# A change to a kernel

A Trainium2 kernel in Tile for eight cores. Each change is traced through the code before it is run; then its result is given, and at the end why.

## The inputs

From the reference program:

~~~python
kernel_name = 'mk_decoder_preln_d1_seqx_r8_a9c4f9'
~~~

The reference program's inputs, by name, type and shape, before any split over the cores:

~~~text
x: bfloat16 [32, 100, 256]
ctx_512: bfloat16 [32, 1444, 64]
L0_attn_Wq: bfloat16 [256, 256]
L0_attn_bq: bfloat16 [256]
L0_attn_Wk: bfloat16 [256, 256]
L0_attn_bk: bfloat16 [256]
L0_attn_Wv: bfloat16 [256, 256]
L0_attn_bv: bfloat16 [256]
L0_attn_Wg: bfloat16 [256, 256]
L0_attn_bg: bfloat16 [256]
L0_attn_Wo: bfloat16 [256, 256]
L0_attn_bo: bfloat16 [256]
L0_attn_gn_w: bfloat16 [256]
L0_attn_gn_b: bfloat16 [256]
L0_attn_decay: bfloat16 [16]
L0_xattn_Wq: bfloat16 [2048, 256]
L0_xattn_w_kc_q: bfloat16 [16, 128, 192]
L0_xattn_w_kc_kv: bfloat16 [16, 128, 64]
L0_xattn_W_qr: bfloat16 [16, 192, 64]
L0_xattn_W_kr: bfloat16 [16, 64, 64]
L0_xattn_Wo: bfloat16 [256, 2048]
L0_ffn_w1: bfloat16 [704, 256]
L0_ffn_w2: bfloat16 [704, 256]
L0_ffn_w3: bfloat16 [256, 704]
~~~

## The kernel

This version passes the check below.

~~~python
import numpy as np
import ml_dtypes
import concourse.bass as bass
import concourse.tile as tile
from concourse import mybir
BF = mybir.dt.bfloat16
F32 = mybir.dt.float32
ALU = mybir.AluOpType
AF = mybir.ActivationFunctionType
AX = mybir.AxisListType
N_CORES = 8
B, S, E, H, HD = 4, 100, 256, 16, 16
K, DQ, R, DC, L = 128, 192, 64, 64, 1444
FH, FC, FP = 704, 6, 88
LT, LMAIN, LTAIL = 12, 11, 36
PM, P1, P2, P3, PS, PW = 0, 256, 432, 608, 800, 808
NCH = 14
LN_EPS = 1e-5
FFN_EPS = 1e-8
def input_shard_spec():
    ax = ("core_a", "core_b", "hbm")
    return {
        "x": (ax, None, None),
        "ctx_512": (ax, None, None),
        "L0_xattn_Wo": (None, ax),
        "L0_xattn_w_kc_kv": (ax, None, None),
        "L0_ffn_w1": (ax, None),
        "L0_ffn_w2": (ax, None),
        "L0_ffn_w3": (ax, None),
    }
def _rope_tables(length, dim):
    inv = (1.0 / 10000.0 ** (np.arange(0, dim, 2, dtype=np.float32) / np.float32(dim))).astype(np.float32)
    f = np.arange(length, dtype=np.float32)[:, None] * inv[None, :]
    return np.repeat(np.sin(f), 2, axis=-1), np.repeat(np.cos(f), 2, axis=-1)
def _bf(a):
    return np.ascontiguousarray(a).astype(ml_dtypes.bfloat16)
def _constants():
    c = {}
    d = np.arange(S)[None, :] - np.arange(S)[:, None]
    dm = np.zeros((128, 2 * S), np.float32)
    dm[:S] = np.stack([np.maximum(d, 0), (d >= 0).astype(np.float32)], 1).reshape(S, 2 * S)
    c["c1"] = _bf(np.concatenate([np.eye(128, dtype=np.float32), dm], 1))
    sin, cos = _rope_tables(S, DQ)
    q = 3 * (np.arange(128)[:, None] % 64) + np.arange(6)[None, :] % 3
    far = (q + 96) % DQ
    cq = cos[:, q]
    sq = np.where((q < 96)[None], sin[:, far], -sin[:, far])
    qt = np.stack([cq, sq], 0).transpose(2, 0, 3, 1)
    sin, cos = _rope_tables(L, DC)
    sg = np.concatenate([-sin[:, :32], sin[:, 32:]], -1)
    kt = np.zeros((128, 2, LT, DC), np.float32)
    for n, t in enumerate((cos, sg)):
        kt[:, n, :LMAIN] = t[: 128 * LMAIN].reshape(128, LMAIN, DC)
        kt[:LTAIL, n, LMAIN] = t[128 * LMAIN:]
    c["c2"] = _bf(np.concatenate([qt.reshape(128, -1), kt.reshape(128, -1)], 1))
    return c
def kernel(tc, ins, outs):
    nc = tc.nc
    V, G, A, T, SY = nc.vector, nc.gpsimd, nc.scalar, nc.tensor, nc.sync
    out = outs[0]
    consts = {k: nc.inline_tensor(v, name="tab_" + k) for k, v in _constants().items()}
    import contextlib
    st = contextlib.ExitStack()
    with st:
        wp = st.enter_context(tc.sbuf_pool(name="wp", bufs=1))
        wk = st.enter_context(tc.sbuf_pool(name="wk", bufs=2))
        w1p = st.enter_context(tc.sbuf_pool(name="w1p", bufs=1))
        ms = st.enter_context(tc.psum_pool(name="ms", bufs=2))
        sc = st.enter_context(tc.psum_pool(name="sc", bufs=2))
        avp = st.enter_context(tc.psum_pool(name="avp", bufs=1))
        st.enter_context(tc.block(schedule_with_timeline_sim=True))
        rot = [0]
        spread = [True]
        def psum(shape, dt=F32):
            n = int(np.prod(shape[1:]))
            rot[0] += 1
            if spread[0] and rot[0] % 2:
                t = sc.tile([128, 1024 if dt == F32 else 2048], dt, name="s", tag="s")
            else:
                t = ms.tile([128, 512 if dt == F32 else 1024], dt, name="mt", tag="mt")
            ap = t[0:shape[0], 0:n]
            if len(shape) == 3:
                ap = ap.rearrange("p (a b) -> p a b", a=shape[1])
            return ap
        def nat(key, t, sl):
            SY.dma_start(out=t[sl] if sl is not None else t[:], in_=ins["L0_attn_" + key][:, :].rearrange("(k p) n -> p k n", p=128))
        xt = wp.tile([S, B, E], BF, name="xt")
        SY.dma_start(out=xt[:, 0, :], in_=ins["x"][0])
        c1 = wp.tile([128, 128 + 2 * S], BF, name="c1")
        A.dma_start(out=c1[:], in_=consts["c1"][:, :])
        wqn = wp.tile([128, 2, E], BF, name="wqn")
        wkn = wp.tile([128, 2, E], BF, name="wkn")
        brow = wp.tile([128, 7, E], BF, name="brow")
        dec = wp.tile([S, H], BF, name="dec")
        wvg = wp.tile([128, 2, 2 * E], BF, name="wvg")
        nat("Wq", wqn, None)
        A.dma_start(out=wkn[:], in_=ins["L0_attn_Wk"][:, :].rearrange("(k p) n -> p k n", p=128))
        nat("Wv", wvg, (slice(None), slice(None), slice(0, E)))
        nat("Wg", wvg, (slice(None), slice(None), slice(E, 2 * E)))
        SY.dma_start(out=xt[:, 1:, :], in_=ins["x"][1:].rearrange("b s e -> s b e"))
        for n, key in enumerate(("bq", "bk", "bv", "bg", "bo", "gn_w", "gn_b")):
            if n == 2:
                A.dma_start(out=dec[:], in_=ins["L0_attn_decay"][None, :].to_broadcast([S, H]))
            A.dma_start(out=brow[:, n, :], in_=ins["L0_attn_" + key][None, :].to_broadcast([128, E]))
        wkq = wp.tile([128, 8, 2, DQ], BF, name="wkq", tag="t6")
        wxq = wp.tile([128, 8, 2, E], BF, name="wxq", tag="t8")
        wkqv = ins["L0_xattn_w_kc_q"][:, :, :].rearrange("(g t) (p s) q -> (t p) g (s q)", t=2, s=2)
        wxqv = ins["L0_xattn_Wq"][:, :].rearrange("(g p s) n -> p g (s n)", g=8, s=2)
        for hh in range(2):
            SY.dma_start(out=wkq[:, 4 * hh:4 * hh + 4].rearrange("p g s n -> p g (s n)"), in_=wkqv[:, 4 * hh:4 * hh + 4])
            SY.dma_start(out=wxq[:, 4 * hh:4 * hh + 4].rearrange("p g s n -> p g (s n)"), in_=wxqv[:, 4 * hh:4 * hh + 4])
        won = wp.tile([128, 2, E], BF, name="won")
        nat("Wo", won, None)
        wqc = wp.tile([128, 8, 3, 64], BF, name="wqc")
        SY.dma_start(out=wqc[:].rearrange("p g t r -> p g (t r)"), in_=ins["L0_xattn_W_qr"][:, :, :].rearrange("(g t) (p s) r -> (t p) g (s r)", t=2, s=3))
        mhalf = wp.tile([128, H], F32, name="mhalf")
        G.memset(mhalf[:], -0.5)
        ctn = wp.tile([128, B, LT, DC], BF, name="ctn")
        G.memset(ctn[:, :, LMAIN, :], 0.0)
        c2 = wp.tile([128, 12 * S + 2 * LT * DC], BF, name="c2")
        SY.dma_start(out=c2[:], in_=consts["c2"][:, :])
        SY.dma_start(out=ctn[:, 0:1, 0:LMAIN, :], in_=ins["ctx_512"][0:1, 0:128 * LMAIN, :].rearrange("b (p c) d -> p b c d", p=128))
        SY.dma_start(out=ctn[0:LTAIL, :, LMAIN, :], in_=ins["ctx_512"][:, 128 * LMAIN:, :].rearrange("b p d -> p b d"))
        wkrn = wp.tile([128, 8, 128], BF, name="wkrn")
        G.memset(wkrn[:].bitcast(F32), 0.0)
        wkr = ins["L0_xattn_W_kr"][:, :, :].rearrange("(p t) d r -> t d p r", t=2)
        SY.dma_start(out=wkrn[0:64, :, 0:64], in_=wkr[0])
        SY.dma_start(out=wkrn[64:128, :, 64:128], in_=wkr[1])
        SY.dma_start(out=ctn[:, 1:, 0:LMAIN, :], in_=ins["ctx_512"][1:, 0:128 * LMAIN, :].rearrange("b (p c) d -> p b c d", p=128))
        wxo = wp.tile([128, 2, 256], BF, name="wxo")
        SY.dma_start(out=wxo[:], in_=ins["L0_xattn_Wo"][:, :].rearrange("(k p) n -> p k n", p=128))
        wkv = wp.tile([128, 2, DC], BF, name="wkv")
        SY.dma_start(out=wkv[:], in_=ins["L0_xattn_w_kc_kv"][:, :, :].rearrange("h k d -> k h d"))
        w12n = wp.tile([FP, 2, E], BF, name="w12n")
        SY.dma_start(out=w12n[:, 0, :], in_=ins["L0_ffn_w1"][:, :])
        SY.dma_start(out=w12n[:, 1, :], in_=ins["L0_ffn_w2"][:, :])
        w3n = wp.tile([32, FH], BF, name="w3n")
        SY.dma_start(out=w3n[:], in_=ins["L0_ffn_w3"][:, :])
        ident = c1[:, 0:128]
        dtab = c1[0:S, 128:128 + 2 * S].rearrange("p (a b) -> p a b", a=2)
        qtab = c2[:, 0:12 * S].rearrange("p (u c s) -> p u c s", u=2, c=6)
        ktab = c2[:, 12 * S:].rearrange("p (u c d) -> p u c d", u=2, c=LT)
        onesf = wp.tile([128, 128], F32, name="onesf")
        x1 = wp.tile([S, B, E], F32, name="x1")
        v1 = [wp.tile([S, H, HD + 1], BF, name="v1_%d" % b) for b in range(B)]
        G.memset(v1[0][:, :, HD:], 1.0)
        qz = [wp.tile([128, 2, 8, S], BF, name="qz%d" % b) for b in range(B)]
        wpad = wp.tile([128, 2, 2, 16, 32], BF, name="wpad")
        bpad = wp.tile([128, 2, 16, 32], BF, name="bpad", tag="t2")
        bcol = wp.tile([128, 8], F32, name="bcol")
        dmat = wp.tile([S, H, S], BF, name="dmat")
        darg = wp.tile([S, H, S], F32, name="darg", tag="t10")
        V.memset(wpad[:, :, :, :, 16:32].bitcast(F32), 0.0)
        def prep_r():
            for n, w in enumerate((wqn, wkn)):
                V.tensor_scalar(out=wpad[:, n, :, :, 0:16], in0=w[:].rearrange("p k (h d) -> p k h d", d=16),
                                scalar1=0.25 if n == 0 else 1.0, scalar2=None, op0=ALU.mult)
        def prep_b():
            V.memset(bpad[:, :, :, 16:32].bitcast(F32), 0.0)
            for n in range(2):
                V.tensor_scalar(out=bpad[:, n, :, 0:16], in0=brow[:, n, :].rearrange("p (h d) -> p h d", d=16),
                                scalar1=0.25 if n == 0 else 1.0, scalar2=None, op0=ALU.mult)
            bt = psum([128, 8, 128], BF)
            for n in range(2):
                for c in range(4):
                    T.transpose(bt[:, n * 4 + c, :], bpad[:, n, 4 * c:4 * c + 4, :].rearrange("p h d -> p (h d)"), ident)
            V.tensor_copy(out=bcol[:], in_=bt[:, :, 0])
        def prep_d():
            decv = dec[:].rearrange("p (c i) -> p i c", c=4)
            for i in range(4):
                (G if i % 2 else V).tensor_tensor(out=darg[:, 4 * i:4 * i + 4], in0=dtab[:, 0:1, :].to_broadcast([S, 4, S]),
                                in1=decv[:, i, :].unsqueeze(2).to_broadcast([S, 4, S]), op=ALU.mult)
            A.activation(out=dmat[:], in_=darg[:], func=AF.Exp)
        def prep_e():
            V.tensor_tensor(out=dmat[:], in0=dmat[:], in1=dtab[:, 1:2, :].to_broadcast([S, H, S]), op=ALU.mult)
        def evac(eng, out, in_):
            if eng is A:
                A.copy(out=out, in_=in_)
            else:
                eng.tensor_copy(out=out, in_=in_)
        def layernorm(src, dst, kind, mid=None):
            stt = wk.tile([S, 6], F32, name="st6" + kind)
            V.bn_stats(out=stt[:], in_=src)
            mv = wk.tile([S, 2], F32, name="mv" + kind)
            V.bn_aggr(out=mv[:], in_=stt[:])
            rs = wk.tile([S, 2], F32, name="rs" + kind)
            V.tensor_scalar(out=rs[:, 0:1], in0=mv[:, 1:2], scalar1=LN_EPS, scalar2=None, op0=ALU.add)
            G.tensor_tensor(out=rs[:, 1:2], in0=rs[:, 0:1], in1=mhalf[0:S, 0:1], op=ALU.pow)
            if mid is not None:
                mid()
            yield 2
            V.tensor_scalar(out=dst, in0=src, scalar1=mv[:, 0:1], scalar2=rs[:, 1:2], op0=ALU.subtract, op1=ALU.mult)
            yield 2
        def transpose_tok(src, dst, eng):
            p = psum([128, 2, S], BF)
            for k in range(2):
                T.transpose(p[:, k, :], src[:, k * 128:(k + 1) * 128], ident[0:S, 0:S])
            evac(eng, dst[:], p)
        wa = wp.tile([128, 2, 8, 3, 128], BF, name="wa", tag="t12")
        def prep_a():
            for g in range(8):
                ps = [psum([128, 2, DQ]) for _ in range(2)]
                for s_ in range(2):
                    for k in range(2):
                        for t in range(2):
                            T.matmul(ps[t][:, k, :], wxq[64 * t:64 * t + 64, g, s_, k * 128:(k + 1) * 128],
                                     wkq[64 * t:64 * t + 64, g, s_, :], start=(s_ == 0 and k == 0), stop=(s_ == 1), skip_group_check=True)
                for t in range(2):
                    A.copy(out=wa[:, :, g, :, 64 * t:64 * t + 64], in_=ps[t].rearrange("p k (q s) -> p k s q", s=3))
                yield 1
        def rsqrt(y, v, tmp):
            I32 = mybir.dt.int32
            V.tensor_scalar(out=tmp.bitcast(I32), in0=v.bitcast(I32), scalar1=1, scalar2=None, op0=ALU.logical_shift_right)
            V.tensor_scalar(out=y.bitcast(I32), in0=tmp.bitcast(I32), scalar1=-1, scalar2=0x5f3759df, op0=ALU.mult, op1=ALU.add)
            V.tensor_scalar(out=v, in0=v, scalar1=-0.5, scalar2=None, op0=ALU.mult)
            for _ in range(2):
                V.tensor_tensor(out=tmp, in0=y, in1=y, op=ALU.mult)
                V.tensor_tensor(out=tmp, in0=tmp, in1=v, op=ALU.mult)
                V.scalar_tensor_tensor(out=y, in0=tmp, scalar=1.5, in1=y, op0=ALU.add, op1=ALU.mult)
        wkrT = wp.tile([128, 8, 128], BF, name="wkrT")
        wqb = wp.tile([128, 2, 8, 3, 128], BF, name="wqb")
        def prep_z():
            G.memset(wqb[0:64, :, :, :, 64:128].bitcast(F32), 0.0)
            G.memset(wqb[64:128, :, :, :, 0:64].bitcast(F32), 0.0)
        def prep_q(t, parts):
            o = 64 * t
            if 0 in parts:
                V.tensor_copy(out=wqb[o:o + 64, 0, :, :, o:o + 64], in_=wqc[o:o + 64])
            if 1 in parts:
                for hf in range(2):
                    d0, s0 = o + 32 * hf, o + 32 * (1 - hf)
                    G.tensor_copy(out=wqb[d0:d0 + 32, 1, :, :, o:o + 64], in_=wqc[s0:s0 + 32])
        def prep_w():
            p = psum([128, 8, 128], BF)
            for i in range(8):
                T.transpose(p[:, i, :], wkrn[:, i, :], ident)
            V.tensor_copy(out=wkrT[:], in_=p)
        gat = wp.tile([128, 8, PW], BF, name="gat")
        tqt = wp.tile([128, 2 * 2 * 768 + 6 * E], BF, name="tq", tag="t10")
        tq12 = tqt[:, 0:3072].rearrange("p (w k f) -> p w k f", w=2, k=2)
        tq3 = tqt[:, 3072:].rearrange("p (c e) -> p c e", c=6)
        def prep_shared():
            pay = wp.tile([128, PW], BF, name="pay", tag="t2")
            G.memset(pay[:].bitcast(F32), 0.0)
            p = psum([128, 2, E], BF)
            for t in range(2):
                for k in range(2):
                    T.transpose(p[:, t, k * 128:(k + 1) * 128], wxo[:, k, t * 128:(t + 1) * 128], ident)
            woT = wp.tile([128, 2, E], BF, name="woT")
            V.tensor_copy(out=woT[:], in_=p)
            yield 1
            p = psum([128, E])
            for t in range(2):
                T.matmul(p[64 * t:64 * t + 64, :], wkv[:, t, :], woT[:, t, :], start=True, stop=True)
            V.tensor_copy(out=pay[:, PM:PM + E], in_=p)
            yield 1
            p = psum([128, 4, FP], BF)
            for n in range(2):
                for k in range(2):
                    T.transpose(p[:, 2 * n + k, :], w12n[:, n, k * 128:(k + 1) * 128], ident[0:FP, 0:FP])
            V.tensor_copy(out=pay[:, P1:P1 + 4 * FP], in_=p.rearrange("p a b -> p (a b)"))
            yield 1
            p = psum([128, 6, 32], BF)
            for c in range(6):
                w = min(128, FH - 128 * c)
                T.transpose(p[0:w, c, :], w3n[:, 128 * c:128 * c + w], ident[0:32, 0:32])
            p3 = pay[:, P3:P3 + 192].rearrange("p (c e) -> p c e", c=6)
            V.tensor_copy(out=p3[:, 0:5, :], in_=p[:, 0:5, :])
            V.tensor_copy(out=p3[0:64, 5, :], in_=p[0:64, 5, :])
            psf = pay[:, PS:PS + 6].bitcast(F32)
            V.tensor_reduce(out=psf[0:FP, 0:2], in_=w12n[:], axis=AX.X, op=ALU.add, apply_absolute_value=True)
            V.tensor_reduce(out=psf[0:32, 2:3], in_=w3n[:], axis=AX.X, op=ALU.add, apply_absolute_value=True)
            G.memset(onesf[:], 1.0)
            G.memset(tq12[:, :, :, FH:], 0.0)
            with tc.collective(replica_groups=[list(range(8))], shared_outs=[gat[:]], sems=1) as cc:
                cc.remote_dma_broadcast_einops(gat[:].bitcast(mybir.dt.int32), pay[:].bitcast(mybir.dt.int32), remote_sem=cc.sems[0], repeat="R p f -> S p R f")
                cc.wait_inc(cc.sems[0], 16, acquire=[gat[:]])
            yield 1
        def prep_ffn():
            gs = wp.tile([128, 3], F32, name="gs")
            V.tensor_reduce(out=gs[:], in_=gat[:, :, PS:PS + 6].bitcast(F32).rearrange("p r n -> p n r"), axis=AX.X, op=ALU.add)
            p = psum([128, 3])
            yield 1
            T.matmul(p, onesf[:], gs[:], start=True, stop=True)
            thr = wp.tile([128, 2, 3], F32, name="thr")
            V.tensor_scalar(out=thr[:, 0, :], in0=p, scalar1=1.0 / (FH * E), scalar2=FFN_EPS, op0=ALU.mult, op1=ALU.add)
            V.tensor_scalar(out=thr[:, 1, :], in0=thr[:, 0, :], scalar1=-0.5, scalar2=None, op0=ALU.mult)
            V.tensor_scalar(out=thr[:, 0, :], in0=thr[:, 0, :], scalar1=0.5, scalar2=None, op0=ALU.mult)
            for n in range(3):
                if n < 2:
                    src = gat[:, :, P1 + 176 * n:P1 + 176 * n + 176].rearrange("p r (k f) -> p k r f", k=2)
                    dst = tq12[:, n, :, 0:FH].rearrange("p k (r f) -> p k r f", r=8)
                else:
                    src = gat[:, :, P3:P3 + 192].rearrange("p r (c e) -> p c r e", c=6)
                    dst = tq3.rearrange("p c (r e) -> p c r e", r=8)
                for i in range(src.shape[1]):
                    V.tensor_scalar(out=dst[:, i], in0=src[:, i], scalar1=thr[:, 0, n:n + 1], scalar2=None, op0=ALU.is_gt)
                    if i % 2:
                        V.tensor_scalar(out=src[:, i], in0=src[:, i], scalar1=thr[:, 1, n:n + 1], scalar2=None, op0=ALU.is_lt)
                        G.tensor_tensor(out=dst[:, i], in0=src[:, i], in1=dst[:, i], op=ALU.subtract)
                    else:
                        V.scalar_tensor_tensor(out=dst[:, i], in0=src[:, i], scalar=thr[:, 1, n:n + 1], in1=dst[:, i], op0=ALU.is_lt, op1=ALU.subtract)
                    yield 1
        def retention(b, eng, mid=None):
            pre = b < 2
            xn = wk.tile([S, E], BF, name="xnr")
            yield from layernorm(xt[:, b, :], xn[:], "r", mid)
            xnT = wk.tile([128, 2, S], BF, name="xnTr")
            transpose_tok(xn, xnT, V)
            yield 2
            qk = wk.tile([128, 2, 4, S], BF, name="qk")
            for t in range(2):
                p = psum([128, 4, S])
                for c in range(4):
                    for k in range(2):
                        T.matmul(p[:, c, :], wpad[:, t, k, 4 * c:4 * c + 4, :].rearrange("p h d -> p (h d)"), xnT[:, k, :], start=(k == 0), stop=(k == 1))
                V.tensor_tensor(out=qk[:, t], in0=p, in1=bcol[:, t * 4:t * 4 + 4].unsqueeze(2).to_broadcast([128, 4, S]), op=ALU.add)
            yield 2
            rd = wk.tile([S, H, S], BF, name="rd")
            def scores(i):
                pr = psum([S, 4, S])
                for c in range(4):
                    T.matmul(pr[:, c, :], qk[32 * i:32 * i + 32, 1, c, :], qk[32 * i:32 * i + 32, 0, c, :], start=True, stop=True)
                return pr
            def decayed(i, pr):
                V.tensor_tensor(out=rd[:, 4 * i:4 * i + 4, :], in0=pr, in1=dmat[:, 4 * i:4 * i + 4, :], op=ALU.mult)
            prs = [scores(0), scores(1)]
            if b == 0:
                prep_e()
            decayed(0, prs[0])
            decayed(1, prs[1])
            yield 1
            p = psum([S, 2, E])
            for k in range(2):
                T.matmul(p.rearrange("p a b -> p (a b)"), xnT[:, k, :], wvg[:, k, :], start=(k == 0), stop=(k == 1))
            z = wk.tile([S, E], F32, name="z")
            V.tensor_tensor(out=z[:], in0=p[:, 1, :], in1=brow[0:S, 3, :], op=ALU.add)
            V.tensor_tensor(out=v1[b][:, :, 0:HD], in0=p[:, 0, :].rearrange("p (h d) -> p h d", d=HD),
                            in1=brow[0:S, 2, :].rearrange("p (h d) -> p h d", d=HD), op=ALU.add)
            yield 1
            prs = [scores(2), scores(3)]
            decayed(2, prs[0])
            decayed(3, prs[1])
            th = wk.tile([S, E], F32, name="th")
            A.activation(out=th[:], in_=z[:], func=AF.Tanh, scale=0.5)
            G.tensor_tensor(out=x1[:, b, :], in0=xt[:, b, :], in1=brow[0:S, 4, :], op=ALU.add)
            yield 2
            sl = wk.tile([S, E], BF, name="sl")
            V.scalar_tensor_tensor(out=sl[:], in0=th[:], scalar=1.0, in1=z[:], op0=ALU.add, op1=ALU.mult)
            gwb = wk.tile([S, 2, E], BF, name="gwb")
            for u in range(2):
                G.tensor_tensor(out=gwb[:, u, :], in0=sl[:], in1=brow[0:S, 5 + u, :], op=ALU.mult)
            if b == 1:
                yield 1
            pa = psum([S, H, HD + 1])
            for h in range(H):
                c, i = divmod(h, 4)
                T.matmul(pa[:, h, :], rd[:, 4 * i + c, :], v1[b][:, h, :], start=True, stop=True)
            a = w1p.tile([S, H, HD + 1], F32, name="a")
            evac(eng, a[:], pa)
            av = a[:, :, 0:HD]
            sm = wk.tile([S, 8, H], F32, name="sm")
            rsb = wk.tile([S, H], BF, name="rsb")
            sq = w1p.tile([S, H, HD], F32, name="sq")
            if pre:
                A.activation(out=sq[:], in_=av, func=AF.Square)
            else:
                G.tensor_tensor(out=sq[:], in0=av, in1=av, op=ALU.mult)
            V.tensor_reduce(out=sm[:, 0, :], in_=av, axis=AX.X, op=ALU.add)
            V.tensor_tensor(out=sm[:, 3, :], in0=a[:, :, HD], in1=a[:, :, HD], op=ALU.mult)
            V.tensor_scalar(out=sm[:, 0, :], in0=sm[:, 0, :], scalar1=1.0 / HD, scalar2=None, op0=ALU.mult)
            V.tensor_scalar(out=sm[:, 3, :], in0=sm[:, 3, :], scalar1=1.0, scalar2=LN_EPS, op0=ALU.max, op1=ALU.mult)
            V.tensor_tensor(out=sm[:, 2, :], in0=sm[:, 0, :], in1=sm[:, 0, :], op=ALU.mult)
            t1 = w1p.tile([S, H, HD], BF, name="t1")
            t1f = t1[:].rearrange("p h d -> p (h d)")
            V.tensor_tensor(out=t1[:], in0=av, in1=sm[:, 0, :].unsqueeze(2).to_broadcast([S, H, HD]), op=ALU.subtract)
            V.tensor_tensor(out=sm[:, 3, :], in0=sm[:, 3, :], in1=sm[:, 2, :], op=ALU.subtract)
            yield 2
            V.tensor_reduce(out=sm[:, 1, :], in_=sq[:], axis=AX.X, op=ALU.add)
            V.scalar_tensor_tensor(out=sm[:, 4, :], in0=sm[:, 1, :], scalar=1.0 / HD, in1=sm[:, 3, :], op0=ALU.mult, op1=ALU.add)
            if b == 0:
                rsqrt(sm[:, 5, :], sm[:, 4, :], sm[:, 6, :])
            else:
                G.tensor_tensor(out=sm[:, 5, :], in0=sm[:, 4, :], in1=mhalf[0:S, :], op=ALU.pow)
            yield 4
            V.tensor_tensor(out=t1f, in0=t1f, in1=gwb[:, 0, :], op=ALU.mult)
            V.tensor_copy(out=rsb[:], in_=sm[:, 5, :])
            V.tensor_tensor(out=t1[:], in0=t1[:], in1=rsb[:].unsqueeze(2).to_broadcast([S, H, HD]), op=ALU.mult)
            gg = wk.tile([S, E], BF, name="gg")
            V.tensor_tensor(out=gg[:], in0=t1f, in1=gwb[:, 1, :], op=ALU.add)
            yield 3
            ggT = wk.tile([128, 2, S], BF, name="ggT")
            transpose_tok(gg, ggT, eng)
            yield 2
            po = psum([S, E])
            for k in range(2):
                T.matmul(po, ggT[:, k, :], won[:, k, :], start=(k == 0), stop=(k == 1))
            V.scalar_tensor_tensor(out=x1[:, b, :], in0=po, scalar=0.5, in1=x1[:, b, :], op0=ALU.mult, op1=ALU.add)
            yield 1
        def queries(b, eng, mid=None):
            xn = w1p.tile([S, E], BF, name="xnq")
            yield from layernorm(x1[:, b, :], xn[:], "q", mid)
            xnT = w1p.tile([128, 2, S], BF, name="xnTq")
            transpose_tok(xn, xnT, eng)
            yield 2
            uv = w1p.tile([128, 2, 24, S], BF, name="uv")
            for m in range(6):
                p = psum([128, 4, S])
                for j in range(4):
                    g, c = divmod(4 * m + j, 3)
                    for k in range(2):
                        T.matmul(p[:, j, :], wa[:, k, g, c, :], xnT[:, k, :], start=(k == 0), stop=(k == 1))
                src = p
                if eng is A:
                    qb = wk.tile([128, 4, S], BF, name="qb")
                    A.copy(out=qb[:], in_=p)
                    src = qb[:]
                o = m % 3
                for u in range(2):
                    V.tensor_tensor(out=uv[:, u, 4 * m:4 * m + 4, :], in0=src, in1=qtab[:, u, o:o + 4, :], op=ALU.mult)
                yield 1
            qr = wk.tile([128, 2, 4, S], BF, name="qr")
            for m in range(2):
                p = psum([128, 4, S])
                for j in range(4):
                    g = 4 * m + j
                    for u in range(2):
                        for c in range(3):
                            T.matmul(p[:, j, :], wqb[:, u, g, c, :], uv[:, u, 3 * g + c, :], start=(u == 0 and c == 0), stop=(u == 1 and c == 2))
                evac(eng, qr[:, m], p)
                yield 1
            for m in range(2):
                p = psum([128, 4, S])
                for j in range(4):
                    T.matmul(p[:, j, :], wkrT[:, 4 * m + j, :], qr[:, m, j, :], start=True, stop=True)
                for t in range(2):
                    h = slice(64 * t, 64 * t + 64)
                    evac(eng if t else V, qz[b][h, t, 4 * m:4 * m + 4, :], p[h])
                yield 1
        kvr = wp.tile([128, B, LT, DC + 1], BF, name="kvr")
        kvT = wp.tile([128, B, LT, 128], BF, name="kvT")
        def prep_k():
            for b in range(B):
                for t in range(2):
                    G.memset(qz[b][64 * (1 - t):64 * (1 - t) + 64, t].bitcast(F32), 0.0)
            G.memset(kvr[:, :, 0:LMAIN, DC:], 1.0)
            G.memset(kvr[:, :, LMAIN, DC:], 0.0)
            G.memset(kvr[0:LTAIL, :, LMAIN, DC:], 1.0)
            for b in range(1, B):
                G.memset(v1[b][:, :, HD:], 1.0)
        def context(b, eng):
            t1 = w1p.tile([128, LT, DC], BF, name="kt1")
            t2 = w1p.tile([128, LT, DC], BF, name="kt2")
            eng.tensor_tensor(out=t1[:], in0=ctn[:, b], in1=ktab[:, 0], op=ALU.mult)
            if b:
                yield 1
            eng.tensor_tensor(out=t2[:, :, 0:32], in0=ctn[:, b, :, 32:64], in1=ktab[:, 1, :, 0:32], op=ALU.mult)
            eng.tensor_tensor(out=t2[:, :, 32:64], in0=ctn[:, b, :, 0:32], in1=ktab[:, 1, :, 32:64], op=ALU.mult)
            yield 1
            kd = w1p.tile([128, LT, 2, DC], BF, name="kd")
            eng.tensor_tensor(out=kd[:, :, 0, :], in0=t1[:], in1=t2[:], op=ALU.add)
            if b:
                yield 1
            eng.tensor_copy(out=kd[:, :, 1, :], in_=kd[:, :, 0, :])
            eng.tensor_copy(out=kvr[:, b, :, 0:DC], in_=kd[:, :, 0, :])
            yield 3
            for g in range(2):
                p = psum([128, 6, 128], BF)
                for c in range(6):
                    T.transpose(p[:, c, :], kd[:, g * 6 + c].rearrange("p a d -> p (a d)"), ident)
                V.tensor_copy(out=kvT[:, b, 6 * g:6 * g + 6, :], in_=p)
            yield 1
        NP = 3
        pts = [wp.tile([128, 2, 800], BF, name="pt%d" % i) for i in range(NP)]
        zc = wp.tile([128, B, NCH], F32, name="zc")
        zb = wp.tile([128, B, NCH], F32, name="zb")
        pcount = [0]
        def normalise(b, av):
            zr = wk.tile([128, NCH], F32, name="zr")
            cn = wk.tile([128, NCH, DC], BF, name="cn")
            for bk in range(2):
                a3 = av[:, bk, 0:455].rearrange("p (j d) -> p j d", d=65)
                j = slice(7 * bk, 7 * bk + 7)
                V.tensor_copy(out=zc[:, b, j], in_=a3[:, :, 64])
                V.reciprocal(out=zr[:, j], in_=zc[:, b, j])
                V.tensor_tensor(out=cn[:, j, :], in0=a3[:, :, 0:64], in1=zr[:, j].unsqueeze(2).to_broadcast([128, 7, DC]), op=ALU.mult)
            return cn
        carry = []
        def attention(b):
            av = avp.tile([128, 2, 512], F32, name="av")
            def flush(lt, pt, banks):
                for bk in banks:
                    for o in range(7):
                        j = 7 * bk + o
                        c = min(128 * (j // 2), 672)
                        T.matmul(av[:, bk, o * 65:o * 65 + 65], pt[:, j % 2, c:c + 128], kvr[:, b, lt, :],
                                 start=(lt == 0 and o == 0), stop=(lt == LT - 1), skip_group_check=True)
            def tail(lt, pt):
                flush(lt, pt, (1,))
                cns[b] = normalise(b, av)
            for lt in range(LT):
                pt = pts[pcount[0] % NP]
                pcount[0] += 1
                ptv = pt[:].rearrange("p t (f n) -> p t f n", f=2)
                for hf in range(2):
                    s = sc.tile([128, 1024], F32, name="s", tag="s")
                    for t in range(2):
                        T.matmul(s[:, 512 * t:512 * t + 400], kvT[:, b, lt, :], qz[b][:, t, 4 * hf:4 * hf + 4, :], start=True, stop=True)
                    A.activation(out=ptv[:, :, hf, :], in_=s[:].rearrange("p (t n) -> p t n", t=2)[:, :, 0:400], func=AF.Exp)
                    yield 1
                    if lt != 1:
                        for _ in range(2 if lt == 2 else 1):
                            if carry:
                                carry.pop(0)()
                carry.append(lambda lt=lt, pt=pt: flush(lt, pt, (0,)))
                carry.append((lambda lt=lt, pt=pt: flush(lt, pt, (1,))) if lt < LT - 1 else (lambda lt=lt, pt=pt: tail(lt, pt)))
        x2 = wp.tile([S, B, E], F32, name="x2", tag="t6")
        def project(b, eng):
            cn = cns[b]
            ct = w1p.tile([128, 8, S], BF, name="ct")
            p = psum([128, 7, 128], BF)
            for i in range(7):
                T.transpose(p[:, i, :], cn[:, 2 * i:2 * i + 2, :].rearrange("p a d -> p (a d)"), ident)
            cf = ct[:].rearrange("p a b -> p (a b)")
            evac(V, cf[:, 0:768], p[:, 0:6, :].rearrange("p a b -> p (a b)"))
            evac(eng, cf[:, 768:800], p[:, 6, 96:128])
            yield 2
            po = psum([S, E])
            for p in range(8):
                T.matmul(po, ct[:, p, :], gat[:, p, PM:PM + E], start=(p == 0), stop=(p == 7))
            V.tensor_tensor(out=x2[:, b, :], in0=po, in1=x1[:, b, :], op=ALU.add)
            yield 1
        ys = [wp.tile([S, E], BF, name="y%d" % b) for b in range(B)]
        def ffn(b, eng):
            xn = w1p.tile([S, E], BF, name="xnf")
            yield from layernorm(x2[:, b, :], xn[:], "f")
            xnT = w1p.tile([128, 2, S], BF, name="xnTf")
            transpose_tok(xn, xnT, eng)
            yield 2
            hid = w1p.tile([128, FC, S], BF, name="hid")
            for c0, n in ((0, 4), (4, 2)):
                th = w1p.tile([128, 4, S], F32, name="fth")
                for w in range(2):
                    p = psum([128, n, S])
                    for c in range(n):
                        for k in range(2):
                            o = 128 * (c0 + c)
                            T.matmul(p[:, c, :], tq12[:, w, k, o:o + 128], xnT[:, k, :], start=(k == 0), stop=(k == 1))
                    if w == 0:
                        A.activation(out=th[:, 0:n], in_=p, func=AF.Tanh, scale=-0.5)
                    else:
                        V.scalar_tensor_tensor(out=hid[:, c0:c0 + n, :], in0=th[:, 0:n], scalar=1.0, in1=p, op0=ALU.add, op1=ALU.mult)
                    yield 1
            po = psum([S, E])
            for c in range(FC):
                w = min(128, FH - 128 * c)
                T.matmul(po, hid[0:w, c, :], tq3[0:w, c, :], start=(c == 0), stop=(c == FC - 1))
            V.scalar_tensor_tensor(out=ys[b][:], in0=po, scalar=0.5, in1=x2[:, b, :], op0=ALU.mult, op1=ALU.add)
            yield 1
        def run(g, n=99):
            for _ in range(n):
                if next(g, 0) == 0:
                    break
        def chain(*gs):
            for g in gs:
                yield from g
        def idle(n):
            for _ in range(n):
                yield 1
        def window(att, *chains):
            due = [[0, c] for c in chains]
            n = 0
            def step():
                for d in due:
                    if d[0] <= n:
                        d[0] = n + (next(d[1], 0) or 1000)
            while next(att, 0):
                step()
                n += 1
            while any(d[0] < 1000 for d in due):
                step()
                n += 1
        cns = {}
        EN = mybir.EngineType
        ALL = {EN.PE, EN.DVE, EN.Activation, EN.Pool}
        r0, r1, wa_, k0 = retention(0, A, prep_r), retention(1, A), prep_a(), context(0, G)
        q0 = queries(0, A)
        with tc.manual_schedule(engines=ALL):
            run(r0, 3)
            prep_b()
            prep_d()
            run(r0, 1)
            run(r1, 1)
            run(r0, 3)
            prep_z()
            prep_k()
            run(r0, 1)
            run(r1, 1)
            run(wa_, 3)
            run(r0, 1)
            run(k0, 1)
            run(wa_)
            run(r0, 1)
            prep_q(0, (0,))
            prep_q(1, (0,))
            run(r1, 1)
            run(r0)
            prep_w()
            run(q0, 1)
            run(r1, 1)
            run(k0, 1)
            run(q0, 1)
            run(r1, 1)
            run(q0, 2)
            prep_q(0, (1,))
            prep_q(1, (1,))
            run(r1, 1)
            run(q0, 1)
            run(k0)
            run(r1, 1)
            run(q0, 2)
            run(r1, 1)
            run(q0, 2)
            run(r1, 1)
            run(q0)
        spread[0] = False
        with contextlib.nullcontext():
            window(attention(0), chain(r1, queries(1, A)), chain(context(1, G), context(2, G)), chain(idle(3), retention(2, V)), chain(idle(4), prep_shared()))
            window(attention(1), chain(queries(2, A)), chain(retention(3, V)), chain(prep_ffn(), context(3, G)))
            window(attention(2), chain(queries(3, A)), chain(idle(2), project(0, V), ffn(0, V)))
        ev2 = [wp.tile([S, 2, N_CORES, E], BF, name="ev%d" % i, tag=("t8", "t12")[i]) for i in range(2)]
        ev = [ev2[b // 2][:, b % 2] for b in range(B)]
        ov = out[:, :, :].rearrange("(r b) s e -> s r b e", b=B)
        def send(cc, b, i):
            cc.remote_dma_broadcast_einops(ev[b], ys[b][:], remote_sem=cc.sems[i], repeat="R p f -> S p R f")
        def store(cc, b, i):
            cc.wait_inc(cc.sems[i], 16, acquire=[ev[b]])
            SY.dma_start(out=ov[:, :, b, :], in_=ev[b])
        with tc.collective(replica_groups=[list(range(8))], shared_outs=[ev[0]], sems=1) as cc:
            send(cc, 0, 0)
            store(cc, 0, 0)
        with tc.collective(replica_groups=[list(range(8))], shared_outs=[ev[1], ev2[1][:]], sems=3) as cc:
            with contextlib.nullcontext():
                window(attention(3), chain(project(1, V), ffn(1, V)), chain(idle(6), project(2, V), ffn(2, V)))
                run(iter([f() or 1 for f in carry]))
                spread[0] = True
                run(project(3, A))
                run(ffn(3, A))
            for b in range(1, B):
                send(cc, b, b - 1)
            for b in range(1, B):
                store(cc, b, b - 1)
~~~

## The check

Each version is built for the chip and then run in the instruction-level simulator with its race detector on. The run must end, and the outputs must be finite and agree with the reference within bounds. A version can fail by a data race, a semaphore race, a deadlock, NaN or inf, wrong values, a read of memory that it has not written, or a refusal by the build. The simulator fills memory that was never written with NaN and refuses most reads of bytes that still belong to an earlier tile. Tile gives a tile its slot at its first write; tiles of one tag take their slots in the order in which the code first writes them, while other ready work may be reordered; a deadlock over slots is found when the kernel is built. The race detector takes semaphore waits and drains, with what follows from them, as order. Queue order serves between TensorE's matmuls and transposes, except in the row-tile case below; on another engine it does not order a compute instruction's write after an earlier compute instruction's read, whatever the distance. It also counts as data races, when nothing orders them, two engines on one PSUM bank and 32-partition quadrant, reads included; two matmuls from different row tiles of one tiling mode into one bank and quadrant; and two Pool instructions in which different Q7 cores both read or both write the same 16 partitions, the cores being counted from each operand's start partition. A wait on an engine's compute instruction covers its earlier compute instructions. Most reads of SBUF or PSUM bytes last written under another tensor's name are refused, padding included.

## Change 1, to the kernel above

~~~diff
--- before.py
+++ after.py
@@ -144,7 +144,7 @@
         x1 = wp.tile([S, B, E], F32, name="x1")
         v1 = [wp.tile([S, H, HD + 1], BF, name="v1_%d" % b) for b in range(B)]
         G.memset(v1[0][:, :, HD:], 1.0)
-        qz = [wp.tile([128, 2, 8, S], BF, name="qz%d" % b) for b in range(B)]
+        qz = [wp.tile([128, 8, S], BF, name="qz%d" % b) for b in range(B)]
         wpad = wp.tile([128, 2, 2, 16, 32], BF, name="wpad")
         bpad = wp.tile([128, 2, 16, 32], BF, name="bpad", tag="t2")
         bcol = wp.tile([128, 8], F32, name="bcol")
@@ -404,45 +404,39 @@
             transpose_tok(xn, xnT, eng)
             yield 2
             uv = w1p.tile([128, 2, 24, S], BF, name="uv")
-            for m in range(6):
+            qr = wk.tile([128, 2, 4, S], BF, name="qr")
+            for hf in range(2):
+                for m in range(3 * hf, 3 * hf + 3):
+                    p = psum([128, 4, S])
+                    for j in range(4):
+                        g, c = divmod(4 * m + j, 3)
+                        for k in range(2):
+                            T.matmul(p[:, j, :], wa[:, k, g, c, :], xnT[:, k, :], start=(k == 0), stop=(k == 1))
+                    src = p
+                    if eng is A:
+                        qb = wk.tile([128, 4, S], BF, name="qb")
+                        A.copy(out=qb[:], in_=p)
+                        src = qb[:]
+                    o = m % 3
+                    for u in range(2):
+                        V.tensor_tensor(out=uv[:, u, 4 * m:4 * m + 4, :], in0=src, in1=qtab[:, u, o:o + 4, :], op=ALU.mult)
+                    yield 1
                 p = psum([128, 4, S])
                 for j in range(4):
-                    g, c = divmod(4 * m + j, 3)
-                    for k in range(2):
-                        T.matmul(p[:, j, :], wa[:, k, g, c, :], xnT[:, k, :], start=(k == 0), stop=(k == 1))
-                src = p
-                if eng is A:
-                    qb = wk.tile([128, 4, S], BF, name="qb")
-                    A.copy(out=qb[:], in_=p)
-                    src = qb[:]
-                o = m % 3
-                for u in range(2):
-                    V.tensor_tensor(out=uv[:, u, 4 * m:4 * m + 4, :], in0=src, in1=qtab[:, u, o:o + 4, :], op=ALU.mult)
-                yield 1
-            qr = wk.tile([128, 2, 4, S], BF, name="qr")
-            for m in range(2):
-                p = psum([128, 4, S])
-                for j in range(4):
-                    g = 4 * m + j
+                    g = 4 * hf + j
                     for u in range(2):
                         for c in range(3):
                             T.matmul(p[:, j, :], wqb[:, u, g, c, :], uv[:, u, 3 * g + c, :], start=(u == 0 and c == 0), stop=(u == 1 and c == 2))
-                evac(eng, qr[:, m], p)
+                evac(eng, qr[:, hf], p)
                 yield 1
-            for m in range(2):
                 p = psum([128, 4, S])
                 for j in range(4):
-                    T.matmul(p[:, j, :], wkrT[:, 4 * m + j, :], qr[:, m, j, :], start=True, stop=True)
-                for t in range(2):
-                    h = slice(64 * t, 64 * t + 64)
-                    evac(eng if t else V, qz[b][h, t, 4 * m:4 * m + 4, :], p[h])
+                    T.matmul(p[:, j, :], wkrT[:, 4 * hf + j, :], qr[:, hf, j, :], start=True, stop=True)
+                evac(eng, qz[b][:, 4 * hf:4 * hf + 4, :], p)
                 yield 1
         kvr = wp.tile([128, B, LT, DC + 1], BF, name="kvr")
         kvT = wp.tile([128, B, LT, 128], BF, name="kvT")
         def prep_k():
-            for b in range(B):
-                for t in range(2):
-                    G.memset(qz[b][64 * (1 - t):64 * (1 - t) + 64, t].bitcast(F32), 0.0)
             G.memset(kvr[:, :, 0:LMAIN, DC:], 1.0)
             G.memset(kvr[:, :, LMAIN, DC:], 0.0)
             G.memset(kvr[0:LTAIL, :, LMAIN, DC:], 1.0)
@@ -470,65 +464,71 @@
                     T.transpose(p[:, c, :], kd[:, g * 6 + c].rearrange("p a d -> p (a d)"), ident)
                 V.tensor_copy(out=kvT[:, b, 6 * g:6 * g + 6, :], in_=p)
             yield 1
-        NP = 3
-        pts = [wp.tile([128, 2, 800], BF, name="pt%d" % i) for i in range(NP)]
+        NP = 6
+        pts = [wp.tile([128, 2, 400], BF, name="pt%d" % i) for i in range(NP)]
         zc = wp.tile([128, B, NCH], F32, name="zc")
         zb = wp.tile([128, B, NCH], F32, name="zb")
         pcount = [0]
-        def normalise(b, av):
-            zr = wk.tile([128, NCH], F32, name="zr")
-            cn = wk.tile([128, NCH, DC], BF, name="cn")
-            for bk in range(2):
-                a3 = av[:, bk, 0:455].rearrange("p (j d) -> p j d", d=65)
-                j = slice(7 * bk, 7 * bk + 7)
-                V.tensor_copy(out=zc[:, b, j], in_=a3[:, :, 64])
-                V.reciprocal(out=zr[:, j], in_=zc[:, b, j])
-                V.tensor_tensor(out=cn[:, j, :], in0=a3[:, :, 0:64], in1=zr[:, j].unsqueeze(2).to_broadcast([128, 7, DC]), op=ALU.mult)
-            return cn
+        def normalise(b, ps, av):
+            zr = wk.tile([128, 7], F32, name="zr")
+            sa = wk.tile([128, 7, DC + 1], F32, name="sa")
+            cn = wk.tile([128, 8, DC], BF, name="cn")
+            saf = sa[:].rearrange("p j d -> p (j d)")
+            V.tensor_copy(out=saf, in_=av[:, 0, 0:455])
+            V.tensor_tensor(out=saf, in0=saf, in1=av[:, 1, 0:455], op=ALU.add)
+            zv = zc[:, b, 7 * ps:7 * ps + 7]
+            V.tensor_copy(out=zv, in_=sa[:, :, DC])
+            V.reciprocal(out=zr[:], in_=zv)
+            V.tensor_tensor(out=cn[:, 0:7, :], in0=sa[:, :, 0:DC], in1=zr[:].unsqueeze(2).to_broadcast([128, 7, DC]), op=ALU.mult)
+            V.tensor_copy(out=cn[:, 7, :], in_=cn[:, 6, :])
+            cns[b, ps] = cn
         carry = []
         def attention(b):
-            av = avp.tile([128, 2, 512], F32, name="av")
-            def flush(lt, pt, banks):
-                for bk in banks:
-                    for o in range(7):
-                        j = 7 * bk + o
-                        c = min(128 * (j // 2), 672)
-                        T.matmul(av[:, bk, o * 65:o * 65 + 65], pt[:, j % 2, c:c + 128], kvr[:, b, lt, :],
-                                 start=(lt == 0 and o == 0), stop=(lt == LT - 1), skip_group_check=True)
-            def tail(lt, pt):
-                flush(lt, pt, (1,))
-                cns[b] = normalise(b, av)
-            for lt in range(LT):
-                pt = pts[pcount[0] % NP]
-                pcount[0] += 1
-                ptv = pt[:].rearrange("p t (f n) -> p t f n", f=2)
-                for hf in range(2):
+            for ps in range(2):
+                avs = []
+                def flush(lt, pt, os, avs=avs, ps=ps):
+                    if not avs:
+                        avs.append(avp.tile([128, 2, 512], F32, name="av"))
+                    av = avs[0]
+                    for o in os:
+                        for g in range(2 if lt < LMAIN else 1):
+                            h = slice(64 * g, 64 * g + 64)
+                            c = 128 * (o // 2)
+                            w = pt[h, o % 2, c:c + 128] if o < 6 else pt[h, :, 336:400]
+                            T.matmul(av[:, g, o * 65:o * 65 + 65], w, kvr[h, b, lt, :],
+                                     start=(lt == 0 and o == 0), stop=(lt == LT - 1 - g), skip_group_check=True)
+                    if lt == LT - 1 and os[-1] == 6:
+                        normalise(b, ps, av)
+                for lt in range(LT):
+                    pt = pts[pcount[0] % NP]
+                    pcount[0] += 1
                     s = sc.tile([128, 1024], F32, name="s", tag="s")
                     for t in range(2):
-                        T.matmul(s[:, 512 * t:512 * t + 400], kvT[:, b, lt, :], qz[b][:, t, 4 * hf:4 * hf + 4, :], start=True, stop=True)
-                    A.activation(out=ptv[:, :, hf, :], in_=s[:].rearrange("p (t n) -> p t n", t=2)[:, :, 0:400], func=AF.Exp)
+                        h = slice(64 * t, 64 * t + 64)
+                        T.matmul(s[:, 512 * t:512 * t + 400], kvT[h, b, lt, :], qz[b][h, 4 * ps:4 * ps + 4, :], start=True, stop=True)
+                    A.activation(out=pt[:], in_=s[:].rearrange("p (t n) -> p t n", t=2)[:, :, 0:400], func=AF.Exp)
                     yield 1
-                    if lt != 1:
-                        for _ in range(2 if lt == 2 else 1):
+                    if lt not in (1, 2):
+                        for _ in range(2 if lt in (3, 4) else 1):
                             if carry:
                                 carry.pop(0)()
-                carry.append(lambda lt=lt, pt=pt: flush(lt, pt, (0,)))
-                carry.append((lambda lt=lt, pt=pt: flush(lt, pt, (1,))) if lt < LT - 1 else (lambda lt=lt, pt=pt: tail(lt, pt)))
+                    carry.append(lambda lt=lt, pt=pt, flush=flush: flush(lt, pt, range(7)))
         x2 = wp.tile([S, B, E], F32, name="x2", tag="t6")
-        def project(b, eng):
-            cn = cns[b]
-            ct = w1p.tile([128, 8, S], BF, name="ct")
-            p = psum([128, 7, 128], BF)
-            for i in range(7):
+        def project(b, ps, eng):
+            cn = cns[b, ps]
+            ct = w1p.tile([128, 4, S], BF, name="ct")
+            p = psum([128, 4, 128], BF)
+            for i in range(4):
                 T.transpose(p[:, i, :], cn[:, 2 * i:2 * i + 2, :].rearrange("p a d -> p (a d)"), ident)
             cf = ct[:].rearrange("p a b -> p (a b)")
-            evac(V, cf[:, 0:768], p[:, 0:6, :].rearrange("p a b -> p (a b)"))
-            evac(eng, cf[:, 768:800], p[:, 6, 96:128])
+            evac(eng, cf[:, 0:384], p[:, 0:3, :].rearrange("p a b -> p (a b)"))
+            for t in range(2):
+                V.tensor_copy(out=cf[64 * t:64 * t + 64, 384:400], in_=p[64 * t:64 * t + 64, 3, 64 * t + 48:64 * t + 64])
             yield 2
             po = psum([S, E])
-            for p in range(8):
-                T.matmul(po, ct[:, p, :], gat[:, p, PM:PM + E], start=(p == 0), stop=(p == 7))
-            V.tensor_tensor(out=x2[:, b, :], in0=po, in1=x1[:, b, :], op=ALU.add)
+            for i in range(4):
+                T.matmul(po, ct[:, i, :], gat[:, 4 * ps + i, PM:PM + E], start=(i == 0), stop=(i == 3))
+            V.tensor_tensor(out=x2[:, b, :], in0=po, in1=(x2 if ps else x1)[:, b, :], op=ALU.add)
             yield 1
         ys = [wp.tile([S, E], BF, name="y%d" % b) for b in range(B)]
         def ffn(b, eng):
@@ -580,6 +580,9 @@
             while any(d[0] < 1000 for d in due):
                 step()
                 n += 1
+        def both(b):
+            yield from project(b, 0, V)
+            yield from project(b, 1, V)
         cns = {}
         EN = mybir.EngineType
         ALL = {EN.PE, EN.DVE, EN.Activation, EN.Pool}
@@ -618,16 +621,13 @@
             run(q0, 1)
             run(k0)
             run(r1, 1)
+            run(q0, 1)
             run(q0, 2)
-            run(r1, 1)
-            run(q0, 2)
-            run(r1, 1)
-            run(q0)
         spread[0] = False
         with contextlib.nullcontext():
-            window(attention(0), chain(r1, queries(1, A)), chain(context(1, G), context(2, G)), chain(idle(3), retention(2, V)), chain(idle(4), prep_shared()))
+            window(attention(0), chain(q0, r1, queries(1, A)), chain(context(1, G), context(2, G)), chain(idle(3), retention(2, V)), chain(idle(4), prep_shared()))
             window(attention(1), chain(queries(2, A)), chain(retention(3, V)), chain(prep_ffn(), context(3, G)))
-            window(attention(2), chain(queries(3, A)), chain(idle(2), project(0, V), ffn(0, V)))
+            window(attention(2), chain(queries(3, A)), chain(idle(5), both(0), ffn(0, V)))
         ev2 = [wp.tile([S, 2, N_CORES, E], BF, name="ev%d" % i, tag=("t8", "t12")[i]) for i in range(2)]
         ev = [ev2[b // 2][:, b % 2] for b in range(B)]
         ov = out[:, :, :].rearrange("(r b) s e -> s r b e", b=B)
@@ -641,10 +641,10 @@
             store(cc, 0, 0)
         with tc.collective(replica_groups=[list(range(8))], shared_outs=[ev[1], ev2[1][:]], sems=3) as cc:
             with contextlib.nullcontext():
-                window(attention(3), chain(project(1, V), ffn(1, V)), chain(idle(6), project(2, V), ffn(2, V)))
+                window(attention(3), chain(both(1), ffn(1, V)), chain(idle(6), both(2), ffn(2, V)), chain(idle(18), project(3, 0, V)))
                 run(iter([f() or 1 for f in carry]))
                 spread[0] = True
-                run(project(3, A))
+                run(project(3, 1, A))
                 run(ffn(3, A))
             for b in range(1, B):
                 send(cc, b, b - 1)
~~~

### Trace

1. Hunks in order.
- `qz` becomes `[128, 8, S]`, one per batch.
- `queries` is split into two `hf` halves. `qr` moves up, and `qz` is evacuated whole.
- `prep_k` loses the `qz` zero memsets.
- `pts` becomes six tiles of `[128, 2, 400]`.
- `normalise` gains `ps`, adds two PSUM banks into `sa` and makes an 8-row `cn` (pool `wk`, 2 slots).
- `attention` runs two passes with 64-row matmuls. Each pass takes its own `av`.
- `project` works per pass and `both` chains two passes.
- The prologue stops `q0` half way and drops two `r1` runs. The windows change to match.

2. Are the removed zeros still needed? Before, a 128-row contraction needed the other half of `qz` zero. Now `kvT[h, b, lt, :]` against `qz[b][h, 4 * ps:4 * ps + 4, :]` contracts 64 rows only. `kd` holds the same keys in both `a` halves, so `kvT` rows 0..63 and 64..127 both carry them. `wkrn` is block diagonal, so `p` rows 64t.. belong to head parity t. `evac(eng, qz[b][:, 4 * hf:4 * hf + 4, :], p)` writes all 128 rows; two halves fill 8 groups. No byte is left unwritten.

3. Queries order. For hf=0, m=0..2 writes `uv` indices 0..11, and g=0..3 reads 3g+c up to 11. For hf=1, m=3..5 writes 12..23 and g=4..7 reads those. In the prologue `q0` advances 1+1+2 (two layernorm steps, transpose, m0), then `prep_q(.,(1,))`, then m1, m2, then 2 (`qr` and `qz` of half 0). `wqb` is complete before the first `qr` matmul. The rest of `q0` is five steps at n=0..4 of window 0. Pass 1 of `attention(0)` first reads half 1 at its 13th step, n=12, so the write precedes the read in code.

4. `r1` has taken seven steps in the prologue. After `q0` it resumes near n=5: `gwb` at 5, `a`/`t1` at 6, statistics at 8, `gg` at 12. `retention(2)` starts at 3 and reaches its `a`/`t1` at 15. The single-slot `w1p` tiles are therefore last read earlier in code than their next write.

5. Score PSUM. `s[:, 512 * t:512 * t + 400]` puts row tile 0 in the first 2 KiB bank and row tile 64 in the second. Could two row tiles meet in one bank? No: t selects both the rows and the bank. Slot reuse follows the `Exp` read.

6. Value PSUM. Group g reads rows 64g.. and writes bank g of `av`. For lt=0, o=0, `start` clears bank g once; o=1..6 find clear bits and overwrite, as the Trainium skill's PSUM page states for a first matmul that clears the whole bank. Middle trip lt=5: 14 matmuls, all adding. Last trip lt=11: g=0 only, rows 0..63; the tail is 36 rows, and rows 36..63 have zero context and a zero ones-column. `stop` falls at lt=11 for g=0 and lt=10 for g=1, each bank's last. Banks in all: `ms` 2, `sc` 4, `av` 2, which is 8.

7. Query chunks. o=0..5 take columns 0, 128, 256 of parity o%2. o=6 takes `pt[h, :, 336:400]`, 2 × 64 = 128 stationary columns with a step of 400 between the halves. Is that legal? The SBUF page gives an operand a start plus step/count pairs after the partition dimension, so the pattern is encodable; whether the builder wants a flat stationary operand is not printed. Output rows 0..63 are parity 0 and 64..127 parity 1, of queries 336..399. In `normalise`, row 7 copies row 6, so in `project` transposed rows 64t.. hold the dims, and columns `64 * t + 48:64 * t + 64` are queries 384..399 of parity t. They land in `cf[64t.., 384:400]`. Correct.

8. `normalise` operands. The copy reads bank 0; the add reads `saf` from SBUF and bank 1 from PSUM, so one PSUM input. `zc`, `zr` and `cn` are written before being read. In-place `saf` uses the same addresses. `project` accumulates pairs 0..3 onto `x1`, then 4..7 onto `x2`, matching `gat[:, 4 * ps + i]`.

9. Carry. In pass 0: lt0..2 append three; lt3 pops two, lt4 pops two, afterwards one each. At the end one remains, lt11, popped at lt0 of the next pass. So `normalise(0,0)` comes in window 0 at n≈13, (0,1) early in window 1, (1,0) at n≈13 of window 1, (1,1) early in window 2, and (3,1) in the final list. `avs` is filled at the first flush, after the previous pass's `normalise`. At most three flushes wait and six `pt` tiles exist.

10. `cn` slots. Names 1, 2, 3 are (0,0), (0,1), (1,0), with two slots. (1,0) needs `cn` (0,0) free, but `project(0, 0, V)` is written at n=5 of window 2, later in code. Does a cycle follow? That project needs `x1`, `gat`, `ct` and an `mt` slot. Earlier `mt` tiles come from `queries(2)`, `retention(3)`, `prep_ffn` (PSUM of its threshold), `context(3)` and `queries(3)`. None reads `cn`, `av` or `pt` of batch 1. While (1,0) waits, `spread[0]` is False, so `psum` never takes an `s` slot. These windows are outside `manual_schedule`, so ready work may be moved ahead, and the project can release the slot.

11. The same for (1,1), which needs `project(0, 1, V)`, and (2,0), which needs `project(1, 0, V)`, written inside the second collective. Before it in `mt` order stand `ffn(0)` tiles, independent of (2,0). `ev2[1]` needs `wa` free, read last by `queries(3)`, also independent. Whether opening a collective bars moving later work ahead is not printed. (2,1) needs `project(1, 1, V)` and (3,0) needs `project(2, 0, V)`; no ring shows. `project(3, 0, V)` at n=18 finds its name, set at n≈13.

12. Space: `pts` unchanged at 9600 bytes, `qz` down 6400, `cn` down 1536, `ct` down 800, `sa` up 3640. The total falls. In `project(3, 1, A)`, ScalarE and VectorE read one bank of `p`; same-bank accesses by two engines are serialised.

13. Weighing. Indices, banks and flags close. The riskiest access is the third `cn` write, closed by `spread[0] = False`, the independence of the `mt` users and the reordering outside `manual_schedule`, leaving some chance of a slot deadlock; the two-level stationary pattern is a smaller risk. A pass is forecast, with deadlock the next likeliest.

Verdict before the run: it passes the check (chance of passing: 60 in 100).

### Result

The version was refused by the build.

~~~text
AssertionError: matmul: the stationary operand (lhsT) lowers to [[800, 64], [400, 2], [1, 64]], which must be a [K, M] pattern with exactly one free dimension (got 3 dims including the partition dim); slice or rearrange lhsT so its free dims merge (the compiler back end: "RHS AP can only have one free dimension")
~~~

## Trying a fix

Step 7 left open whether `pt[h, :, 336:400]` must be flat; the message's [[800, 64], [400, 2], [1, 64]] is that operand, refused. Each parity's 64 contiguous columns need their own matmul, into rows 64u of bank g. Splitting keeps `pt` and `project` unchanged. No other changed lhsT repeats it.

~~~diff
--- before.py
+++ after.py
@@ -495,7 +495,8 @@
                             h = slice(64 * g, 64 * g + 64)
                             c = 128 * (o // 2)
-                            w = pt[h, o % 2, c:c + 128] if o < 6 else pt[h, :, 336:400]
-                            T.matmul(av[:, g, o * 65:o * 65 + 65], w, kvr[h, b, lt, :],
-                                     start=(lt == 0 and o == 0), stop=(lt == LT - 1 - g), skip_group_check=True)
+                            ws = [(slice(0, 128), pt[h, o % 2, c:c + 128])] if o < 6 else [(slice(64 * u, 64 * u + 64), pt[h, u, 336:400]) for u in range(2)]
+                            for r, w in ws:
+                                T.matmul(av[r, g, o * 65:o * 65 + 65], w, kvr[h, b, lt, :],
+                                         start=(lt == 0 and o == 0), stop=(lt == LT - 1 - g), skip_group_check=True)
                     if lt == LT - 1 and os[-1] == 6:
                         normalise(b, ps, av)
~~~

Each stationary operand now has one free dimension, and the two outputs fill rows 0..63 and 64..127 as `project` expects. The o=0 `start` has already cleared all four quadrants of bank g, and one row tile still serves each bank. New are 64 by 64 tiles. The larger remaining risk is the `cn` ring across the collectives, where a slot deadlock may have been hidden; a pass is somewhat likelier. Chance of passing: 64 in 100.

The patched version passed the check.

The run confirms that the stationary operands now build and that the outputs agree; no slot deadlock arose and no race was reported, though the patched version was not run on a chip. The patch cures the fault for the check, with the two passes and the 64-row contractions kept. It gives up the single matmul for chunk 6: that chunk now takes two per bank, so a middle trip issues 16 instead of 14. Separate matmuls are one cure, not the only one: the two runs copied side by side would also give a stationary operand with one free dimension.

## Why change 1 failed

The deciding rule comes from the message: a stationary operand is [K, M] with one free dimension. Two parity runs of 64 columns merge only if the second starts where the first ends, and in a `[128, 2, 400]` tile it starts 400 columns after the first's start. Before the change, `pt[:, j % 2, c:c + 128]`, clamped by `min(128 * (j // 2), 672)`, never crossed parities.

On a chip. The build refuses this version, so no program exists and nothing reaches a chip.

The trace in hindsight. Step 7 reached the right place and let it go. It leaned on the general operand encoding and left the builder's demand open, and step 13 ranked this below a `cn` slot deadlock.

An encoding that holds several dimensions does not show that a stationary operand may use them. The printed code gave a hint: `wpad[:, t, k, 4 * c:4 * c + 4, :]` carries `.rearrange("p h d -> p (h d)")` before it becomes one.

The deadlock feared in steps 10 and 11 did not occur: the patched version keeps the same `cn` slots and window order. The bank split of step 5 and the carry count of step 9 hold on recounting.

To carry over. When a change builds a matmul's stationary operand from a slice that spans two blocks of a tile, write out its step/count pairs and check that the free dimensions merge into one; here two runs of 64 columns, 400 apart, could not.
